# A change to a kernel

A Trainium2 kernel in Tile for eight cores. Each change is traced through the code before it is run; then its result is given, and at the end why.

## The inputs

From the reference program:

~~~python
kernel_name = 'mk_decoder_postln_d1_seqx_r8_c1697f'
~~~

The reference program's inputs, by name, type and shape, before any split over the cores:

~~~text
x: bfloat16 [8, 128, 128]
ctx_1024: bfloat16 [8, 128, 128]
mask_BxS2_ff0: bfloat16 [8, 128]
L0_attn_gate_w: bfloat16 [128, 1, 7]
L0_attn_gate_b: bfloat16 [128]
L0_attn_cand_w: bfloat16 [128, 1, 7]
L0_attn_cand_b: bfloat16 [128]
L0_attn_log_decay: bfloat16 [128]
L0_attn_out_w: bfloat16 [128, 128]
L0_attn_out_b: bfloat16 [128]
L0_attn_norm_w: bfloat16 [128]
L0_xattn_Wq: bfloat16 [128, 128]
L0_xattn_bq: bfloat16 [128]
L0_xattn_Wk: bfloat16 [128, 128]
L0_xattn_bk: bfloat16 [128]
L0_xattn_Wv: bfloat16 [128, 128]
L0_xattn_bv: bfloat16 [128]
L0_xattn_Wp: bfloat16 [128, 128]
L0_xattn_bp: bfloat16 [128]
L0_ffn_router_gate: bfloat16 [8, 128]
L0_ffn_w_gate: bfloat16 [8, 512, 128]
L0_ffn_router_up: bfloat16 [8, 128]
L0_ffn_w_up: bfloat16 [8, 512, 128]
L0_ffn_router_down: bfloat16 [8, 512]
L0_ffn_w_down: bfloat16 [8, 128, 512]
~~~

## The kernel

This version passes the check below.

~~~python
import math
import ml_dtypes
import numpy as np
from concourse import mybir
F32 = mybir.dt.float32
BF = mybir.dt.bfloat16
F16 = mybir.dt.float16
ALU = mybir.AluOpType
ACTF = mybir.ActivationFunctionType
AX = mybir.AxisListType
ET = mybir.EngineType
CAP = 3.3895e38
RMS_EPS = 1.1920929e-07
LN_EPS = 1e-05
C3 = ("core_a", "core_b", "hbm")
def input_shard_spec():
    return {
        "x": (C3, None, None),
        "ctx_1024": (C3, None, None),
        "mask_BxS2_ff0": (C3, None),
    }
def kernel(tc, ins, outs):
    nc = tc.nc
    out = outs[0]
    P = 128
    H = 16
    r = np.arange(P)
    d = r[None, :] - r[:, None]
    parts = [np.where(d > 0, -CAP, CAP), np.where(d < 0, -CAP, CAP), (r[:, None] // 8 == np.arange(H)[None, :])]
    cst = nc.inline_tensor(np.concatenate([np.asarray(a, np.float32) for a in parts], axis=1).astype(ml_dtypes.bfloat16), name="consts")
    cid = nc.inline_tensor(np.concatenate([np.eye(P), np.eye(P) - 1.0 / P], axis=1).astype(np.float32).astype(ml_dtypes.bfloat16), name="ident_c")
    with tc.sbuf_pool(name="c", bufs=1) as cp, tc.psum_pool(name="ps", bufs=8) as pp:
        def T(name, shape, dt=BF):
            return cp.tile(shape, dt, name=name)
        def PS(shape, dt=F32):
            return pp.tile(shape, dt, name="bank", tag="bank")
        xTp = T("xTp", [P, 160])
        xs_ = T("x_s", [P, P]); ctx = T("ctx", [P, P]); ow = T("ow", [P, P])
        con = T("con", [P, 2 * P + H]); idt = T("idt", [P, 2 * P])
        gw = T("gw", [P, 7]); cw = T("cw", [P, 7])
        gbr = T("gbr", [1, P]); cbr = T("cbr", [1, P])
        bvr = T("bvr", [1, P]); bpr = T("bpr", [1, P]); bqr = T("bqr", [1, P])
        ldec = T("ldec", [P, 1]); bk = T("bk", [P, 1]); obc = T("obc", [P, 1]); nwc = T("nwc", [P, 1]); bpl = T("bpl", [P, 1])
        wq = T("wq", [P, P]); wk = T("wk", [P, P]); wv = T("wv", [P, P]); wp = T("wp", [P, P])
        mcol = T("mcol", [P, 1]); mrow = T("mrow", [P, P])
        rgu = T("rgu", [16, P]); rdn = T("rdn", [8, 512])
        wg = [T("wg%d" % i, [P, 1024]) for i in range(4)]
        wu = [T("wu%d" % i, [P, 1024]) for i in range(4)]
        wd = [T("wd%d" % i, [P, 4, 512]) for i in range(2)]
        I = {k: v[tuple(slice(None) for _ in v.shape)] for k, v in ins.items()}
        row = lambda a: a.unsqueeze(0)
        col = lambda a: a.unsqueeze(1)
        sp, act, pool = nc.sync.dma_start, nc.scalar.dma_start, nc.gpsimd.dma_start
        ident = idt[:, 0:P]; cen = idt[:, P:2 * P]
        capq, capk = (con[:, P * i:P * i + P] for i in range(2))
        hm = con[:, 2 * P:2 * P + H]
        bI = lambda t, n: t.unsqueeze(1).to_broadcast([P, n, P])
        bW = lambda w, lo, n: w[:, lo:lo + n].unsqueeze(2).to_broadcast([P, n, P])
        SC = 1.0 / (8.0 ** 0.5)
        with tc.manual_schedule():
            sp(out=xs_[:], in_=I["x"][0])
            act(out=idt[:], in_=cid[:, :])
            nc.scalar.preload_act_table_set("exp_and_others")
            sp(out=gw[:], in_=I["L0_attn_gate_w"].rearrange("d o k -> d (o k)"))
            sp(out=cw[:], in_=I["L0_attn_cand_w"].rearrange("d o k -> d (o k)"))
            sp(out=ow[:], in_=I["L0_attn_out_w"])
            sp(out=nwc[:], in_=col(I["L0_attn_norm_w"]))
            sp(out=wq[:], in_=I["L0_xattn_Wq"])
            sp(out=obc[:], in_=col(I["L0_attn_out_b"]))
            sp(out=ctx[:], in_=I["ctx_1024"][0])
            sp(out=wk[:], in_=I["L0_xattn_Wk"])
            sp(out=wp[:], in_=I["L0_xattn_Wp"])
            sp(out=rgu[0:8, :], in_=I["L0_ffn_router_gate"])
            sp(out=rgu[8:16, :], in_=I["L0_ffn_router_up"])
            sp(out=bpl[:], in_=col(I["L0_xattn_bp"]))
            sp(out=bpr[:], in_=row(I["L0_xattn_bp"]))
            for i in range(4):
                nc.sync.dma_start_transpose(out=wg[i][:], in_=I["L0_ffn_w_gate"][2 * i:2 * i + 2].rearrange("e i h -> (e i) h"))
            for i in range(4):
                nc.sync.dma_start_transpose(out=wu[i][:], in_=I["L0_ffn_w_up"][2 * i:2 * i + 2].rearrange("e i h -> (e i) h"))
            for i in range(2):
                nc.sync.dma_start_transpose(out=wd[i][:], in_=I["L0_ffn_w_down"][4 * i:4 * i + 4].rearrange("e h i -> (e h) i"))
            pool(out=gbr[:], in_=row(I["L0_attn_gate_b"]))
            pool(out=cbr[:], in_=row(I["L0_attn_cand_b"]))
            pool(out=con[:], in_=cst[:, :])
            pool(out=ldec[:], in_=col(I["L0_attn_log_decay"]))
            pool(out=mrow[:], in_=I["mask_BxS2_ff0"].to_broadcast([P, P]))
            wz = T("wz", [P, 512])
            nc.vector.memset(wz[:], 0.0)
            nc.vector.memset(xTp[:, 0:16], 0.0)
            nc.vector.memset(xTp[:, 144:160], 0.0)
            ones = T("ones", [1, P]); halves = T("halves", [1, P])
            nhalf = T("nhalf", [P, 1], F32); epsq = T("epsq", [P, 1], F32)
            eps = T("eps", [P, 2], F32); ones32 = T("ones32", [1, P], F32); epc = T("epc", [1, 1], F32)
            nc.vector.memset(ones[:], 1.0)
            nc.vector.memset(halves[:], 0.5)
            nc.vector.memset(nhalf[:], -0.5)
            nc.vector.memset(epsq[:], LN_EPS)
            nc.vector.memset(eps[:, 0:1], RMS_EPS)
            nc.vector.memset(eps[:, 1:2], LN_EPS)
            nc.vector.memset(ones32[:], 1.0)
            nc.vector.memset(epc[:], math.sqrt(P * LN_EPS))
            vm = T("vm", [P, 17 * P])
            nc.vector.memset(vm[:], 0.0)
            onec = T("onec", [P, 2])
            nc.vector.memset(onec[:], 1.0)
            id16 = T("id16", [P, P], F16)
            def warm(n, w_=512):
                w = PS([P, 512])
                for _ in range(n):
                    nc.tensor.matmul(w[:, 0:w_], lhsT=wz[:, 0:P], rhs=wz[:, 0:w_], start=True, stop=True)
            S = [None] * 4; st = [None] * 4
            def qmask(j):
                S[j] = PS([P, 4, P])
                nc.tensor.matmul(S[j][:], lhsT=ident, rhs=bI(cmq[:], 4), start=True, stop=False)
            def kmask(j):
                st[j] = PS([P, 4, P])
                nc.tensor.matmul(st[j][:], lhsT=ident, rhs=bI(cmk[:], 4), start=True, stop=False)
            def rsqrt(dst, src, mul, eps_):
                t = T(dst.name + "_t", [P, 1], F32)
                nc.scalar.activation(t[:], src, ACTF.Ln, scale=mul, bias=eps_)
                return nc.scalar.activation(dst[:], t[:], ACTF.Exp, scale=-0.5)
            warm(5)
            xtp = PS([P, P], BF)
            nc.tensor.transpose(xtp[:], xs_[:], ident)
            gwh = T("gwh", [P, 7]); gwf = T("gwf", [P, 7], F32); cwf = T("cwf", [P, 7], F32); nwf = T("nwf", [P, 2], F32)
            dga = T("dga", [P, 4, P]); dgb = [T("dgb%d" % k, [P, P]) for k in range(3)]
            dca = T("dca", [P, 2, P]); dcb = T("dcb", [P, 4, P]); dcc = T("dcc", [P, P])
            xpT = T("xpT", [P, P], F16)
            owT = T("owT", [P, P]); ctxT = T("ctxT", [P, P]); own = T("own", [P, P], F16); inwc = T("inwc", [P, P], F16)
            xc = T("xc", [P, P], F32); xsq = T("xsq", [P, P], F32); ex2 = T("ex2", [P, 1], F32)
            wqc = T("wqc", [P, P], F16); wqn = T("wqn", [P, P], F16); owq = T("owq", [P, P], F16)
            bks = T("bks", [P, 1], F32); kT = T("kT", [P, P]); owTc = T("owTc", [P, P], F16)
            cmq = T("cmq", [P, P]); cmk = T("cmk", [P, P])
            tap = lambda k: xTp[:, 13 + k:13 + k + P]
            xT = xTp[:, 16:144]
            nc.vector.tensor_copy(xTp[:, 16:144], xtp[:])
            nc.vector.tensor_scalar(out=gwf[:], in0=gw[:], scalar1=0.5, scalar2=None, op0=ALU.mult)
            nc.vector.tensor_scalar(out=gwh[:], in0=gw[:], scalar1=0.5, scalar2=None, op0=ALU.mult)
            nc.vector.tensor_tensor(out=dga[:], in0=bI(ident, 4), in1=bW(gwh, 0, 4), op=ALU.mult)
            nc.vector.tensor_copy(cwf[:], cw[:])
            nc.vector.tensor_tensor(out=dca[:], in0=bI(ident, 2), in1=bW(cw, 4, 2), op=ALU.mult)
            nc.vector.tensor_copy(nwf[:, 0:1], nwc[:])
            nc.vector.tensor_copy(nwf[:, 1:2], obc[:])
            nc.vector.tensor_scalar(out=own[:], in0=ow[:], scalar1=nwf[:, 0:1], scalar2=0.5, op0=ALU.mult, op1=ALU.mult)
            nc.vector.tensor_scalar(out=xpT[:], in0=xtp[:], scalar1=nwf[:, 1:2], scalar2=None, op0=ALU.add)
            nc.vector.tensor_scalar(out=inwc[:], in0=cen, scalar1=nwf[:, 0:1], scalar2=None, op0=ALU.mult)
            nc.gpsimd.tensor_tensor(out=dcb[:], in0=bI(ident, 4), in1=bW(cw, 0, 4), op=ALU.mult)
            pool(out=mcol[:], in_=I["mask_BxS2_ff0"].rearrange("o s -> s o"))
            pool(out=bk[:], in_=col(I["L0_xattn_bk"]))
            pool(out=wv[:], in_=I["L0_xattn_Wv"])
            pool(out=bvr[:], in_=row(I["L0_xattn_bv"]))
            pool(out=bqr[:], in_=row(I["L0_xattn_bq"]))
            for k in range(3):
                nc.scalar.activation(dgb[k][:], ident, ACTF.Copy, scale=gwf[:, 4 + k:5 + k])
            nc.scalar.activation(dcc[:], ident, ACTF.Copy, scale=cwf[:, 6:7])
            conv = PS([P, 2, P]); xcp = PS([P, P]); trp = PS([P, P], BF); trc = PS([P, P], BF); wcp = PS([P, P]); ocp = PS([P, P])
            nc.tensor.matmul(conv[:, 0, :], lhsT=gbr[:], rhs=halves[:], start=True, stop=False)
            nc.tensor.matmul(conv[:, 1, :], lhsT=cbr[:], rhs=ones[:], start=False, stop=False)
            cv = lambda t, l, k, stop=False: nc.tensor.matmul(conv[:, t, :], lhsT=l, rhs=tap(k), start=False, stop=stop)
            nc.tensor.matmul(xcp[:], lhsT=xT, rhs=cen, start=True, stop=True)
            warm(1)
            cv(0, dgb[0][:], 4)
            nc.tensor.transpose(trp[:], ow[:], ident)
            cv(0, dgb[1][:], 5)
            for k in range(4):
                cv(0, dga[:, k, :], k)
            cv(0, dgb[2][:], 6)
            nc.tensor.matmul(wcp[:], lhsT=cen, rhs=wq[:], start=True, stop=True)
            for k in range(4):
                cv(1, dcb[:, k, :], k)
            for k in range(2):
                cv(1, dca[:, k, :], 4 + k)
            cv(1, dcc[:], 6, True)
            nc.tensor.transpose(trc[:], ctx[:], ident)
            nc.tensor.matmul(ocp[:], lhsT=own[:], rhs=cen, start=True, stop=True)
            decay = T("decay", [P, 1], F32)
            nc.scalar.activation(xsq[:], xcp[:], ACTF.Square, accum_out=ex2[:])
            nc.scalar.activation(owT[:], trp[:], ACTF.Copy, scale=0.5)
            nc.scalar.activation(decay[:], ldec[:], ACTF.Exp)
            nc.scalar.copy(xc[:], xcp[:])
            nc.scalar.copy(wqc[:], wcp[:])
            th = T("th", [P, 2, P], F32)
            nc.scalar.activation(th[:], conv[:], ACTF.Tanh)
            nc.scalar.preload_act_table_set("natural_log_exp_and_others")
            nc.vector.tensor_tensor(out=cmq[:], in0=capq, in1=mrow[:], op=ALU.min)
            nc.vector.tensor_copy(id16[:], ident)
            nc.vector.tensor_copy(ctxT[:], trc[:])
            kp = PS([P, P]); vp = PS([P, P])
            awx = PS([P, 2, P]); awp = awx[:, 0, :]; xwp = awx[:, 1, :]
            nc.tensor.matmul(awp, lhsT=own[:], rhs=wqc[:], start=True, stop=True)
            nc.tensor.matmul(xwp, lhsT=xT, rhs=wqc[:], start=True, stop=True)
            nc.tensor.matmul(kp[:], lhsT=wk[:], rhs=ctxT[:], start=True, stop=True)
            gated = T("gated", [P, P], F32)
            nc.vector.scalar_tensor_tensor(out=gated[:], in0=th[:, 0, :], scalar=1.0, in1=th[:, 1, :], op0=ALU.add, op1=ALU.mult)
            hT = T("hT", [P, P])
            nc.vector.tensor_tensor_scan(out=hT[:], data0=decay[:].to_broadcast([P, P]), data1=gated[:], initial=0.0, op0=ALU.mult, op1=ALU.add)
            nc.vector.tensor_copy(owTc[:], ocp[:])
            nc.vector.tensor_scalar(out=bks[:], in0=bk[:], scalar1=SC, scalar2=None, op0=ALU.mult)
            nc.vector.tensor_scalar(out=kT[:], in0=kp[:], scalar1=SC, scalar2=bks[:], op0=ALU.mult, op1=ALU.add)
            nc.vector.tensor_scalar(out=wqn[:], in0=wqc[:], scalar1=nwf[:, 0:1], scalar2=None, op0=ALU.mult)
            ya = PS([P, P]); yb = PS([P, P])
            nc.tensor.matmul(ya[:], lhsT=xpT[:], rhs=ident, start=True, stop=False)
            nc.tensor.matmul(yb[:], lhsT=xpT[:], rhs=inwc[:], start=True, stop=False)
            qmask(0)
            nc.tensor.matmul(ya[:], lhsT=hT[:], rhs=owT[:], start=False, stop=True)
            nc.tensor.matmul(yb[:], lhsT=hT[:], rhs=owTc[:], start=False, stop=True)
            rwp = PS([P, 16 + P], BF); rtp = rwp[:, 0:16]; wpTp = rwp[:, 16:16 + P]
            rT = T("rT", [P, 16]); wpT = T("wpT", [P, P], F32); rc = T("rc", [P, 16], F32); bp32 = T("bp32", [P, 1], F32)
            nc.tensor.transpose(rtp, rgu[:], ident[0:16, 0:16])
            nc.tensor.transpose(wpTp, wp[:], ident)
            qmask(1)
            sq = T("sq", [P, P], F32); ss = T("ss", [P, 1], F32); rr = T("rr", [P, 1], F32)
            nc.scalar.activation(sq[:], ya[:], ACTF.Square, accum_out=ss[:])
            rsqrt(rr, ss[:], 1.0 / P, eps[:, 0:1])
            xW = T("xW", [P, P], F16); ync = T("ync", [P, P], F32)
            scr = T("scr", [P, P], F32); scr2 = T("scr2", [P, P], F32)
            c2 = T("c2", [P, 1], F32); d2 = T("d2", [P, 1], F32)
            nc.vector.scalar_tensor_tensor(out=scr[:], in0=yb[:], scalar=2.0, in1=xc[:], op0=ALU.mult, op1=ALU.mult, accum_out=d2[:])
            nc.vector.tensor_copy(ync[:], yb[:])
            nc.vector.tensor_tensor(out=cmk[:], in0=capk, in1=mcol[:].to_broadcast([P, P]), op=ALU.min)
            nc.vector.scalar_tensor_tensor(out=scr2[:], in0=yb[:], scalar=1.0, in1=ync[:], op0=ALU.mult, op1=ALU.mult, accum_out=c2[:])
            nc.vector.tensor_copy(owq[:], awp)
            v1 = T("v1", [P, 2], F32); rs1 = T("rs1", [P, 1], F32)
            nc.vector.tensor_scalar(out=v1[:, 0:1], in0=c2[:], scalar1=rr[:], scalar2=d2[:], op0=ALU.mult, op1=ALU.add)
            nc.vector.tensor_scalar(out=v1[:, 1:2], in0=v1[:, 0:1], scalar1=rr[:], scalar2=ex2[:], op0=ALU.mult, op1=ALU.add)
            qw = T("qw", [P, P], F16)
            k16 = [T("k16_%d" % j, [P, 4, P]) for j in range(4)]
            for j in range(4):
                nc.gpsimd.tensor_tensor(out=k16[j][:], in0=bI(kT[:], 4), in1=bW(hm, 4 * j, 4), op=ALU.mult)
            pool(out=rdn[:], in_=I["L0_ffn_router_down"])
            nc.scalar.copy(rT[:], rtp)
            nc.scalar.copy(xW[:], xwp)
            nc.scalar.copy(wpT[:], wpTp)
            yrp = PS([P, P + 16]); ywp = yrp[:, 0:P]; rcp = yrp[:, P:P + 16]
            nc.tensor.matmul(ywp, lhsT=xpT[:], rhs=wqn[:], start=True, stop=False)
            nc.tensor.matmul(rcp, lhsT=cen, rhs=rT[:], start=False, stop=False)
            nc.tensor.matmul(ywp, lhsT=hT[:], rhs=owq[:], start=False, stop=True)
            kmask(0)
            qmask(2)
            kmask(1)
            nc.tensor.matmul(vp[:], lhsT=ctxT[:], rhs=wv[:], start=True, stop=False)
            nc.tensor.matmul(vp[:], lhsT=ones[:], rhs=bvr[:], start=False, stop=True)
            nc.scalar.copy(rc[:], rcp)
            nc.vector.scalar_tensor_tensor(out=qw[:], in0=ywp, scalar=rr[:], in1=xW[:], op0=ALU.mult, op1=ALU.add)
            rsqrt(rs1, v1[:, 1:2], 1.0 / P, eps[:, 1:2])
            nc.scalar.preload_act_table_set("exp_and_others")
            nc.scalar.copy(bp32[:], bpl[:])
            vdst = vm[:, 0:16 * 136].rearrange("p (h c) -> p h c", c=136)[:, :, 0:8]
            nc.vector.tensor_copy(vdst, vp[:].rearrange("p (h c) -> p h c", c=8))
            dr = T("dr", [P, P], F16)
            nc.vector.tensor_scalar(out=dr[:], in0=ident, scalar1=rs1[:], scalar2=None, op0=ALU.mult)
            kmask(2)
            qmask(3)
            nm = [T("nm%d" % j, [P, 4]) for j in range(4)]
            pT = [T("pT%d" % j, [P, 4, P]) for j in range(4)]
            qp = PS([P, P])
            nc.tensor.matmul(qp[:], lhsT=bqr[:], rhs=ones[:], start=True, stop=False)
            nc.tensor.matmul(qp[:], lhsT=qw[:], rhs=dr[:], start=False, stop=True)
            qT = T("qT", [P, P])
            wsum = T("wsum", [P, 1], F32); wpc = T("wpc", [P, P], F16); bsum = T("bsum", [1, 1], F32); bpc = T("bpc", [1, P], F16)
            nc.vector.tensor_copy(qT[:], qp[:])
            z1 = T("z1", [P, P], F32); x1 = T("x1", [P, P], F16)
            nc.vector.scalar_tensor_tensor(out=z1[:], in0=ync[:], scalar=rr[:], in1=xc[:], op0=ALU.mult, op1=ALU.add)
            def kq(j):
                for hh in range(4):
                    nc.tensor.matmul(st[j][:, hh, :], lhsT=k16[j][:, hh, :], rhs=qT[:], start=False, stop=False)
            def scores(j):
                nc.tensor.matmul(S[j][:], lhsT=qT[:], rhs=k16[j][:], start=False, stop=True)
            def expo(j):
                for hh in range(4):
                    nc.tensor.matmul(st[j][:, hh, :], lhsT=nm[j][:, hh:hh + 1].to_broadcast([P, P]), rhs=ident, start=False, stop=(hh == 3))
                nc.scalar.activation(pT[j][:], st[j][:], ACTF.Exp)
            rec = T("rec", [P, H], F32); rex = T("rex", [P, H, 8], F16)
            def totals(j):
                for hh in range(4):
                    t = sums[j // 3]; c = (4 * j + hh) % 12
                    nc.tensor.matmul(t[:, c:c + 1], lhsT=pT[j][:, hh, :], rhs=onec[:, 0:1], start=True, stop=True)
            def attend(j):
                for hh in range(4):
                    h = 4 * j + hh
                    nc.tensor.matmul(av[:], lhsT=vm[:, h * P:(h + 1) * P], rhs=pT[j][:, hh, :], start=(h == 0), stop=(h == 15))
            def recips(lo, n, t):
                nc.vector.reciprocal(rec[:, lo:lo + n], t[:])
                nc.vector.tensor_copy(rex[:, lo:lo + n, :], rec[:, lo:lo + n].unsqueeze(2).to_broadcast([P, n, 8]))
            scores(0)
            scores(1)
            kq(0)
            scores(2)
            scores(3)
            for j in range(4):
                nc.vector.tensor_reduce(out=nm[j][:], in_=S[j][:], axis=AX.X, op=ALU.max, negate=True)
            expo(0)
            kq(1)
            expo(1)
            kmask(3)
            kq(2)
            expo(2)
            kq(3)
            wrp = PS([P, 32]); wrh = T("wrh", [P, 16], F16); wrl = T("wrl", [P, 16], F16); bpR = T("bpR", [1, 16], F32)
            nc.tensor.matmul(wrp[:, 0:16], lhsT=wpT[:], rhs=rc[:], start=True, stop=True)
            nc.tensor.matmul(wrp[0:1, 16:32], lhsT=bp32[:], rhs=rc[:], start=True, stop=True)
            nc.vector.tensor_scalar(out=x1[:], in0=z1[:], scalar1=rs1[:], scalar2=None, op0=ALU.mult)
            nc.vector.tensor_copy(wrh[:], wrp[:, 0:16])
            nc.vector.tensor_copy(bpR[:], wrp[0:1, 16:32])
            nc.vector.tensor_tensor(out=wrl[:], in0=wrp[:, 0:16], in1=wrh[:], op=ALU.subtract)
            nc.vector.tensor_reduce(out=wsum[:], in_=wp[:], axis=AX.X, op=ALU.add)
            nc.vector.tensor_scalar(out=wsum[:], in0=wsum[:], scalar1=1.0 / P, scalar2=None, op0=ALU.mult)
            nc.vector.tensor_scalar(out=wpc[:], in0=wp[:], scalar1=wsum[:], scalar2=None, op0=ALU.subtract)
            nc.vector.tensor_reduce(out=bsum[:], in_=bpr[:], axis=AX.X, op=ALU.add)
            nc.vector.tensor_scalar(out=bsum[:], in0=bsum[:], scalar1=1.0 / P, scalar2=None, op0=ALU.mult)
            nc.vector.tensor_scalar(out=bpc[:], in0=bpr[:], scalar1=bsum[:], scalar2=None, op0=ALU.subtract)
            expo(3)
            av = PS([P, P]); sums = [PS([P, 12]), PS([P, 4])]
            totals(0)
            attend(0)
            totals(1)
            attend(1)
            x1Tp = PS([P, P], F16); x1T = T("x1T", [P, P], F16)
            nc.tensor.transpose(x1Tp[:], x1[:], id16[:])
            nc.scalar.copy(x1T[:], x1Tp[:])
            totals(2)
            attend(2)
            z2 = PS([P, P + 4]); z2t = PS([P, P]); lg = PS([P, 2, 8]); lgf = lg[:].rearrange("p r e -> p (r e)")
            nc.tensor.matmul(z2[:, 0:P], lhsT=id16[:], rhs=x1[:], start=True, stop=False)
            nc.tensor.matmul(z2t[:], lhsT=x1[:], rhs=id16[:], start=True, stop=False)
            totals(3)
            attend(3)
            recips(0, 12, sums[0])
            recips(12, 4, sums[1])
            nc.tensor.matmul(lgf, lhsT=x1T[:], rhs=rT[:], start=True, stop=False)
            nc.tensor.matmul(z2[:, P:P + 1], lhsT=ones32[:], rhs=epc[:], start=False, stop=False)
            nc.tensor.matmul(z2[:, 0:P], lhsT=ones[:], rhs=bpc[:], start=False, stop=False)
            nc.tensor.matmul(z2t[:], lhsT=bpc[:], rhs=ones[:], start=False, stop=False)
            nc.tensor.matmul(lgf, lhsT=ones32[:], rhs=bpR[:], start=False, stop=False)
            avs = T("avs", [P, P], F32); oT = T("oT", [P, P], F16); rB = PS([P, P])
            nc.scalar.copy(avs[:], av[:])
            nc.tensor.matmul(rB[:], lhsT=rex[:].rearrange("p h c -> p (h c)"), rhs=id16[:], start=True, stop=True)
            nc.vector.tensor_tensor(out=oT[:], in0=rB[:], in1=avs[:], op=ALU.mult)
            warm(1)
            nc.tensor.matmul(z2[:, 0:P], lhsT=oT[:], rhs=wpc[:], start=False, stop=True)
            nc.tensor.matmul(lgf, lhsT=oT[:], rhs=wrh[:], start=False, stop=False)
            nc.tensor.matmul(lgf, lhsT=oT[:], rhs=wrl[:], start=False, stop=True)
            nc.tensor.matmul(z2t[:], lhsT=wpc[:], rhs=oT[:], start=False, stop=True)
            rtd = PS([P, 32], BF); rTd = T("rTd", [P, 32])
            for c in range(4):
                nc.tensor.transpose(rtd[:, 8 * c:8 * c + 8], rdn[:, c * P:(c + 1) * P], ident[0:8, 0:8])
            warm(4)
            z2h = T("z2h", [P, P], F16)
            sq2 = T("sq2", [P, P + 1], F32); ss2 = T("ss2", [P, 1], F32); rsh = T("rsh", [P, 1], F32)
            nc.scalar.activation(sq2[:], z2[:, 0:P + 1], ACTF.Square, scale=2.0 / math.sqrt(P), accum_out=ss2[:])
            nc.gpsimd.tensor_tensor(out=rsh[:], in0=ss2[:], in1=nhalf[:], op=ALU.pow)
            nc.scalar.copy(z2h[:], z2t[:])
            m8 = T("m8", [P, 2, 8], F32); hs = T("hs", [P, 2, 1], F32); df = T("df", [P, 2, 8], F32)
            tr = T("tr", [P, 2, 8], F32); mk = T("mk", [P, 2, 8], F32); mkr = T("mkr", [P, 2, 8], F32); pm = T("pm", [P, 2, 8], F16)
            for r_ in range(2):
                nc.vector.max(out=m8[:, r_, :], in_=lg[:, r_, :])
            nc.vector.tensor_tensor(out=hs[:], in0=m8[:, :, 0:1], in1=m8[:, :, 1:2], op=ALU.add)
            nc.vector.tensor_tensor(out=mk[:], in0=lg[:], in1=m8[:, :, 1:2].to_broadcast([P, 2, 8]), op=ALU.is_ge)
            nc.vector.scalar_tensor_tensor(out=df[:], in0=lg[:], scalar=2.0, in1=hs[:].to_broadcast([P, 2, 8]), op0=ALU.mult, op1=ALU.subtract)
            nc.scalar.activation(tr[:], df[:], ACTF.Tanh, scale=rsh[:])
            nc.scalar.copy(rTd[:], rtd[:])
            nc.vector.tensor_scalar(out=mkr[:], in0=mk[:], scalar1=rsh[:], scalar2=None, op0=ALU.mult)
            nc.vector.scalar_tensor_tensor(out=pm[:], in0=tr[:], scalar=1.0, in1=mkr[:], op0=ALU.add, op1=ALU.mult)
            every = T("every", [P, 8, P])
            with tc.collective(replica_groups=[list(range(8))], shared_outs=[every[:]], sems=1) as cc:
                gp = [PS([P, 2, P]) for _ in range(2)]
                tg = T("tg", [P, 4, P], F32); sg = T("sg", [P, 4, P], F32)
                xeT = {}
                def expand(lo, n):
                    cB = PS([P, n, P])
                    x = T("xe%d" % lo, [P, n, P], F16)
                    for q in range(n):
                        i = lo + q
                        nc.tensor.matmul(cB[:, q, :], lhsT=pm[:, i // 8, i % 8:i % 8 + 1].to_broadcast([P, P]), rhs=id16[:], start=True, stop=True)
                        xeT[i] = x[:, q, :]
                    nc.vector.tensor_tensor(out=x[:], in0=cB[:], in1=bI(z2h[:], n), op=ALU.mult)
                wsl = lambda w, e, c: w[e // 2][:, (e % 2) * 512 + c * P:(e % 2) * 512 + (c + 1) * P]
                def gate(lo, n):
                    for e in range(lo, lo + n):
                        for c in range(4):
                            nc.tensor.matmul(gp[c // 2][:, c % 2, :], lhsT=wsl(wg, e, c), rhs=xeT[e], start=(e == 0 and c % 2 == 0), stop=(e == 7 and c % 2 == 1))
                expand(0, 2)
                expand(2, 3)
                expand(5, 3)
                x2f = T("x2f", [P, P], F32)
                gate(0, 2)
                expand(8, 4)
                gate(2, 3)
                expand(12, 4)
                gate(5, 3)
                nc.vector.tensor_scalar(out=x2f[:], in0=z2[:, 0:P], scalar1=rsh[:], scalar2=2.0, op0=ALU.mult, op1=ALU.mult)
                for b in range(2):
                    h2 = slice(2 * b, 2 * b + 2)
                    nc.scalar.activation(tg[:, h2, :], gp[b][:], ACTF.Tanh, scale=0.5)
                    nc.vector.scalar_tensor_tensor(out=sg[:, h2, :], in0=tg[:, h2, :], scalar=1.0, in1=gp[b][:], op0=ALU.add, op1=ALU.mult)
                nc.scalar.preload_act_table_set("natural_log_exp_and_others")
                it = [T("it%d" % c, [P, P]) for c in range(4)]
                u = [PS([P, P]) for c in range(4)]
                for c in range(4):
                    for e in range(4):
                        nc.tensor.matmul(u[c][:], lhsT=wsl(wu, e, c), rhs=xeT[8 + e], start=(e == 0), stop=False)
                for c in range(4):
                    for e in range(4, 8):
                        nc.tensor.matmul(u[c][:], lhsT=wsl(wu, e, c), rhs=xeT[8 + e], start=False, stop=(e == 7))
                    nc.vector.scalar_tensor_tensor(out=it[c][:], in0=u[c][:], scalar=0.5, in1=sg[:, c, :], op0=ALU.mult, op1=ALU.mult)
                dC = PS([P, 3, P]); dA = PS([P, 2, P]); dB = PS([P, 3, P]); lgd = PS([P, 8])
                def downC(c):
                    nc.tensor.matmul(dC[:], lhsT=it[c][:], rhs=wd[1][:, c, P:512], start=(c == 0), stop=(c == 3))
                def downA(c):
                    nc.tensor.matmul(dA[:], lhsT=it[c][:], rhs=wd[0][:, c, 0:256], start=(c == 0), stop=(c == 3))
                def downB(c):
                    nc.tensor.matmul(dB[:, 0:2, :], lhsT=it[c][:], rhs=wd[0][:, c, 256:512], start=(c == 0), stop=False)
                    nc.tensor.matmul(dB[:, 2, :], lhsT=it[c][:], rhs=wd[1][:, c, 0:P], start=False, stop=(c == 3))
                downC(0)
                downC(1)
                downC(2)
                for c in range(4):
                    nc.tensor.matmul(lgd[:], lhsT=it[c][:], rhs=rTd[:, 8 * c:8 * c + 8], start=(c == 0), stop=(c == 3))
                downC(3)
                for c in range(4):
                    downA(c)
                for c in range(4):
                    downB(c)
                m8d = T("m8d", [P, 8], F32); nmd = T("nmd", [P, 1], F32); exd = T("exd", [P, 8], F32); pd = T("pd", [P, 8], F32)
                nc.vector.tensor_reduce(out=nmd[:], in_=lgd[:], axis=AX.X, op=ALU.max, negate=True)
                nc.vector.max(out=m8d[:], in_=lgd[:])
                nc.scalar.activation(exd[:], lgd[:], ACTF.Exp, bias=nmd[:])
                sd = T("sd", [P, 1], F32); nv = T("nv", [P, 1], F32)
                nc.vector.scalar_tensor_tensor(out=pd[:], in0=lgd[:], scalar=m8d[:, 1:2], in1=exd[:], op0=ALU.is_ge, op1=ALU.mult, accum_out=sd[:])
                ep3 = T("ep3", [P, 1], F32); x2s = T("x2s", [P, P], F16)
                nc.gpsimd.tensor_tensor(out=x2s[:], in0=x2f[:], in1=sd[:].to_broadcast([P, P]), op=ALU.mult)
                nc.gpsimd.tensor_tensor(out=nv[:], in0=sd[:], in1=epsq[:], op=ALU.mult)
                nc.gpsimd.tensor_tensor(out=ep3[:], in0=nv[:], in1=sd[:], op=ALU.mult)
                ddA = T("ddA", [P, 2, P]); ddB = T("ddB", [P, 3, P]); ddC = [T("ddC%d" % e, [P, P]) for e in range(3)]
                z3 = PS([P, P])
                for e in range(3):
                    nc.scalar.activation(ddC[e][:], dC[:, e, :], ACTF.Copy, scale=pd[:, 5 + e:6 + e])
                nc.vector.tensor_tensor(out=ddA[:], in0=dA[:], in1=pd[:, 0:2].unsqueeze(2).to_broadcast([P, 2, P]), op=ALU.mult)
                nc.vector.tensor_tensor(out=ddB[:], in0=dB[:], in1=pd[:, 2:5].unsqueeze(2).to_broadcast([P, 3, P]), op=ALU.mult)
                nc.tensor.matmul(z3[:], lhsT=ident, rhs=ddC[0][:], start=True, stop=False)
                nc.tensor.matmul(z3[:], lhsT=id16[:], rhs=x2s[:], start=False, stop=False)
                nc.tensor.matmul(z3[:], lhsT=ident, rhs=ddC[1][:], start=False, stop=False)
                for e in range(2):
                    nc.tensor.matmul(z3[:], lhsT=ident, rhs=ddA[:, e, :], start=False, stop=False)
                nc.tensor.matmul(z3[:], lhsT=ident, rhs=ddC[2][:], start=False, stop=False)
                for e in range(3):
                    nc.tensor.matmul(z3[:], lhsT=ident, rhs=ddB[:, e, :], start=False, stop=(e == 2))
                st3 = T("st3", [P, 6], F32); mv3 = T("mv3", [P, 2], F32); rs3 = T("rs3", [P, 1], F32)
                nc.vector.bn_stats(out=st3[:], in_=z3[:])
                nc.vector.bn_aggr(out=mv3[:], in_=st3[:])
                rsqrt(rs3, mv3[:, 1:2], 1.0, ep3[:])
                o = T("o", [P, P])
                nc.vector.tensor_scalar(out=o[:], in0=z3[:], scalar1=mv3[:, 0:1], scalar2=rs3[:], op0=ALU.subtract, op1=ALU.mult)
                (recv,) = cc.sems
                cc.remote_dma_broadcast_einops(every[:], o[:], remote_sem=recv, repeat="R p f -> S p R f")
                cc.wait_inc(recv, 16, acquire=[every[:]])
        nc.sync.dma_start(out=out.rearrange("b s d -> s b d"), in_=every[:])
~~~

## The check

Each version is built for the chip and then run in the instruction-level simulator with its race detector on. The run must end, and the outputs must be finite and agree with the reference within bounds. A version can fail by a data race, a semaphore race, a deadlock, NaN or inf, wrong values, a read of memory that it has not written, or a refusal by the build. The simulator fills memory that was never written with NaN and refuses most reads of bytes that still belong to an earlier tile. Tile gives a tile its slot at its first write; tiles of one tag take their slots in the order in which the code first writes them, while other ready work may be reordered; a deadlock over slots is found when the kernel is built.

## Change 1, to the kernel above

~~~diff
--- before.py
+++ after.py
@@ -39,7 +39,7 @@
         con = T("con", [P, 2 * P + H]); idt = T("idt", [P, 2 * P])
         gw = T("gw", [P, 7]); cw = T("cw", [P, 7])
         gbr = T("gbr", [1, P]); cbr = T("cbr", [1, P])
-        bvr = T("bvr", [1, P]); bpr = T("bpr", [1, P]); bqr = T("bqr", [1, P])
+        bvr = T("bvr", [1, P]); bqr = T("bqr", [1, P])
         ldec = T("ldec", [P, 1]); bk = T("bk", [P, 1]); obc = T("obc", [P, 1]); nwc = T("nwc", [P, 1]); bpl = T("bpl", [P, 1])
         wq = T("wq", [P, P]); wk = T("wk", [P, P]); wv = T("wv", [P, P]); wp = T("wp", [P, P])
         mcol = T("mcol", [P, 1]); mrow = T("mrow", [P, P])
@@ -73,7 +73,6 @@
             sp(out=rgu[0:8, :], in_=I["L0_ffn_router_gate"])
             sp(out=rgu[8:16, :], in_=I["L0_ffn_router_up"])
             sp(out=bpl[:], in_=col(I["L0_xattn_bp"]))
-            sp(out=bpr[:], in_=row(I["L0_xattn_bp"]))
             for i in range(4):
                 nc.sync.dma_start_transpose(out=wg[i][:], in_=I["L0_ffn_w_gate"][2 * i:2 * i + 2].rearrange("e i h -> (e i) h"))
             for i in range(4):
@@ -131,7 +130,7 @@
             xc = T("xc", [P, P], F32); xsq = T("xsq", [P, P], F32); ex2 = T("ex2", [P, 1], F32)
             wqc = T("wqc", [P, P], F16); wqn = T("wqn", [P, P], F16); owq = T("owq", [P, P], F16)
             bks = T("bks", [P, 1], F32); kT = T("kT", [P, P]); owTc = T("owTc", [P, P], F16)
-            cmq = T("cmq", [P, P]); cmk = T("cmk", [P, P])
+            cmq = T("cmq", [P, P]); cmk = T("cmk", [P, P]); mcf = T("mcf", [P, 1], F32)
             tap = lambda k: xTp[:, 13 + k:13 + k + P]
             xT = xTp[:, 16:144]
             nc.vector.tensor_copy(xTp[:, 16:144], xtp[:])
@@ -146,8 +145,8 @@
             nc.vector.tensor_scalar(out=xpT[:], in0=xtp[:], scalar1=nwf[:, 1:2], scalar2=None, op0=ALU.add)
             nc.vector.tensor_scalar(out=inwc[:], in0=cen, scalar1=nwf[:, 0:1], scalar2=None, op0=ALU.mult)
             nc.gpsimd.tensor_tensor(out=dcb[:], in0=bI(ident, 4), in1=bW(cw, 0, 4), op=ALU.mult)
+            pool(out=bk[:], in_=col(I["L0_xattn_bk"]))
             pool(out=mcol[:], in_=I["mask_BxS2_ff0"].rearrange("o s -> s o"))
-            pool(out=bk[:], in_=col(I["L0_xattn_bk"]))
             pool(out=wv[:], in_=I["L0_xattn_Wv"])
             pool(out=bvr[:], in_=row(I["L0_xattn_bv"]))
             pool(out=bqr[:], in_=row(I["L0_xattn_bq"]))
@@ -186,7 +185,7 @@
             nc.vector.tensor_tensor(out=cmq[:], in0=capq, in1=mrow[:], op=ALU.min)
             nc.vector.tensor_copy(id16[:], ident)
             nc.vector.tensor_copy(ctxT[:], trc[:])
-            kp = PS([P, P]); vp = PS([P, P])
+            kp = PS([P, P])
             awx = PS([P, 2, P]); awp = awx[:, 0, :]; xwp = awx[:, 1, :]
             nc.tensor.matmul(awp, lhsT=own[:], rhs=wqc[:], start=True, stop=True)
             nc.tensor.matmul(xwp, lhsT=xT, rhs=wqc[:], start=True, stop=True)
@@ -210,6 +209,7 @@
             nc.tensor.transpose(rtp, rgu[:], ident[0:16, 0:16])
             nc.tensor.transpose(wpTp, wp[:], ident)
             qmask(1)
+            qmask(2)
             sq = T("sq", [P, P], F32); ss = T("ss", [P, 1], F32); rr = T("rr", [P, 1], F32)
             nc.scalar.activation(sq[:], ya[:], ACTF.Square, accum_out=ss[:])
             rsqrt(rr, ss[:], 1.0 / P, eps[:, 0:1])
@@ -218,7 +218,7 @@
             c2 = T("c2", [P, 1], F32); d2 = T("d2", [P, 1], F32)
             nc.vector.scalar_tensor_tensor(out=scr[:], in0=yb[:], scalar=2.0, in1=xc[:], op0=ALU.mult, op1=ALU.mult, accum_out=d2[:])
             nc.vector.tensor_copy(ync[:], yb[:])
-            nc.vector.tensor_tensor(out=cmk[:], in0=capk, in1=mcol[:].to_broadcast([P, P]), op=ALU.min)
+            nc.vector.tensor_scalar(out=cmk[:], in0=capk, scalar1=mcf[:], scalar2=None, op0=ALU.min)
             nc.vector.scalar_tensor_tensor(out=scr2[:], in0=yb[:], scalar=1.0, in1=ync[:], op0=ALU.mult, op1=ALU.mult, accum_out=c2[:])
             nc.vector.tensor_copy(owq[:], awp)
             v1 = T("v1", [P, 2], F32); rs1 = T("rs1", [P, 1], F32)
@@ -232,36 +232,36 @@
             nc.scalar.copy(rT[:], rtp)
             nc.scalar.copy(xW[:], xwp)
             nc.scalar.copy(wpT[:], wpTp)
-            yrp = PS([P, P + 16]); ywp = yrp[:, 0:P]; rcp = yrp[:, P:P + 16]
+            nc.scalar.copy(mcf[:], mcol[:])
+            side = PS([P, 3 * P + 16]); ywp = side[:, 0:P]; vp = side[:, P:2 * P]; qp = side[:, 2 * P:3 * P]; rcp = side[:, 3 * P:3 * P + 16]
             nc.tensor.matmul(ywp, lhsT=xpT[:], rhs=wqn[:], start=True, stop=False)
             nc.tensor.matmul(rcp, lhsT=cen, rhs=rT[:], start=False, stop=False)
-            nc.tensor.matmul(ywp, lhsT=hT[:], rhs=owq[:], start=False, stop=True)
+            nc.tensor.matmul(vp, lhsT=ctxT[:], rhs=wv[:], start=False, stop=False)
             kmask(0)
-            qmask(2)
             kmask(1)
-            nc.tensor.matmul(vp[:], lhsT=ctxT[:], rhs=wv[:], start=True, stop=False)
-            nc.tensor.matmul(vp[:], lhsT=ones[:], rhs=bvr[:], start=False, stop=True)
+            nc.tensor.matmul(ywp, lhsT=hT[:], rhs=owq[:], start=False, stop=False)
+            nc.tensor.matmul(vp, lhsT=ones[:], rhs=bvr[:], start=False, stop=False)
             nc.scalar.copy(rc[:], rcp)
             nc.vector.scalar_tensor_tensor(out=qw[:], in0=ywp, scalar=rr[:], in1=xW[:], op0=ALU.mult, op1=ALU.add)
             rsqrt(rs1, v1[:, 1:2], 1.0 / P, eps[:, 1:2])
             nc.scalar.preload_act_table_set("exp_and_others")
             nc.scalar.copy(bp32[:], bpl[:])
             vdst = vm[:, 0:16 * 136].rearrange("p (h c) -> p h c", c=136)[:, :, 0:8]
-            nc.vector.tensor_copy(vdst, vp[:].rearrange("p (h c) -> p h c", c=8))
+            nc.vector.tensor_copy(vdst, vp.rearrange("p (h c) -> p h c", c=8))
             dr = T("dr", [P, P], F16)
             nc.vector.tensor_scalar(out=dr[:], in0=ident, scalar1=rs1[:], scalar2=None, op0=ALU.mult)
+            qmask(3)
             kmask(2)
-            qmask(3)
             nm = [T("nm%d" % j, [P, 4]) for j in range(4)]
             pT = [T("pT%d" % j, [P, 4, P]) for j in range(4)]
-            qp = PS([P, P])
-            nc.tensor.matmul(qp[:], lhsT=bqr[:], rhs=ones[:], start=True, stop=False)
-            nc.tensor.matmul(qp[:], lhsT=qw[:], rhs=dr[:], start=False, stop=True)
+            nc.tensor.matmul(qp, lhsT=bqr[:], rhs=ones[:], start=False, stop=False)
+            nc.tensor.matmul(qp, lhsT=qw[:], rhs=dr[:], start=False, stop=True)
             qT = T("qT", [P, P])
-            wsum = T("wsum", [P, 1], F32); wpc = T("wpc", [P, P], F16); bsum = T("bsum", [1, 1], F32); bpc = T("bpc", [1, P], F16)
-            nc.vector.tensor_copy(qT[:], qp[:])
+            wsum = T("wsum", [P, 1], F32); wpc = T("wpc", [P, P], F16); bpc = T("bpc", [1, P], F16)
+            nc.vector.tensor_copy(qT[:], qp)
             z1 = T("z1", [P, P], F32); x1 = T("x1", [P, P], F16)
             nc.vector.scalar_tensor_tensor(out=z1[:], in0=ync[:], scalar=rr[:], in1=xc[:], op0=ALU.mult, op1=ALU.add)
+            nc.vector.tensor_reduce(out=wsum[:], in_=wp[:], axis=AX.X, op=ALU.add)
             def kq(j):
                 for hh in range(4):
                     nc.tensor.matmul(st[j][:, hh, :], lhsT=k16[j][:, hh, :], rhs=qT[:], start=False, stop=False)
@@ -288,32 +288,29 @@
             kq(0)
             scores(2)
             scores(3)
+            kmask(3)
             for j in range(4):
                 nc.vector.tensor_reduce(out=nm[j][:], in_=S[j][:], axis=AX.X, op=ALU.max, negate=True)
             expo(0)
             kq(1)
             expo(1)
-            kmask(3)
             kq(2)
             expo(2)
             kq(3)
-            wrp = PS([P, 32]); wrh = T("wrh", [P, 16], F16); wrl = T("wrl", [P, 16], F16); bpR = T("bpR", [1, 16], F32)
-            nc.tensor.matmul(wrp[:, 0:16], lhsT=wpT[:], rhs=rc[:], start=True, stop=True)
-            nc.tensor.matmul(wrp[0:1, 16:32], lhsT=bp32[:], rhs=rc[:], start=True, stop=True)
             nc.vector.tensor_scalar(out=x1[:], in0=z1[:], scalar1=rs1[:], scalar2=None, op0=ALU.mult)
-            nc.vector.tensor_copy(wrh[:], wrp[:, 0:16])
-            nc.vector.tensor_copy(bpR[:], wrp[0:1, 16:32])
-            nc.vector.tensor_tensor(out=wrl[:], in0=wrp[:, 0:16], in1=wrh[:], op=ALU.subtract)
-            nc.vector.tensor_reduce(out=wsum[:], in_=wp[:], axis=AX.X, op=ALU.add)
-            nc.vector.tensor_scalar(out=wsum[:], in0=wsum[:], scalar1=1.0 / P, scalar2=None, op0=ALU.mult)
-            nc.vector.tensor_scalar(out=wpc[:], in0=wp[:], scalar1=wsum[:], scalar2=None, op0=ALU.subtract)
-            nc.vector.tensor_reduce(out=bsum[:], in_=bpr[:], axis=AX.X, op=ALU.add)
-            nc.vector.tensor_scalar(out=bsum[:], in0=bsum[:], scalar1=1.0 / P, scalar2=None, op0=ALU.mult)
-            nc.vector.tensor_scalar(out=bpc[:], in0=bpr[:], scalar1=bsum[:], scalar2=None, op0=ALU.subtract)
+            nc.vector.scalar_tensor_tensor(out=wpc[:], in0=wsum[:].to_broadcast([P, P]), scalar=-1.0 / P, in1=wp[:], op0=ALU.mult, op1=ALU.add)
             expo(3)
             av = PS([P, P]); sums = [PS([P, 12]), PS([P, 4])]
             totals(0)
             attend(0)
+            wrp = PS([P, 32 + P]); wrh = T("wrh", [P, 16], F16); wrl = T("wrl", [P, 16], F16); bpR = T("bpR", [1, 16], F32)
+            nc.tensor.matmul(wrp[:, 0:16], lhsT=wpT[:], rhs=rc[:], start=True, stop=True)
+            nc.tensor.matmul(wrp[0:1, 16:32], lhsT=bp32[:], rhs=rc[:], start=True, stop=True)
+            nc.tensor.matmul(wrp[0:1, 32:32 + P], lhsT=bpl[:], rhs=cen, start=True, stop=True)
+            nc.scalar.copy(bpc[:], wrp[0:1, 32:32 + P])
+            nc.vector.tensor_copy(wrh[:], wrp[:, 0:16])
+            nc.vector.tensor_copy(bpR[:], wrp[0:1, 16:32])
+            nc.vector.tensor_tensor(out=wrl[:], in0=wrp[:, 0:16], in1=wrh[:], op=ALU.subtract)
             totals(1)
             attend(1)
             x1Tp = PS([P, P], F16); x1T = T("x1T", [P, P], F16)
@@ -404,14 +401,14 @@
                     for e in range(4, 8):
                         nc.tensor.matmul(u[c][:], lhsT=wsl(wu, e, c), rhs=xeT[8 + e], start=False, stop=(e == 7))
                     nc.vector.scalar_tensor_tensor(out=it[c][:], in0=u[c][:], scalar=0.5, in1=sg[:, c, :], op0=ALU.mult, op1=ALU.mult)
-                dC = PS([P, 3, P]); dA = PS([P, 2, P]); dB = PS([P, 3, P]); lgd = PS([P, 8])
+                dC = PS([P, 3, P]); dA = PS([P, 3, P]); dB = PS([P, 2, P]); lgd = PS([P, 8])
                 def downC(c):
                     nc.tensor.matmul(dC[:], lhsT=it[c][:], rhs=wd[1][:, c, P:512], start=(c == 0), stop=(c == 3))
                 def downA(c):
-                    nc.tensor.matmul(dA[:], lhsT=it[c][:], rhs=wd[0][:, c, 0:256], start=(c == 0), stop=(c == 3))
+                    nc.tensor.matmul(dA[:], lhsT=it[c][:], rhs=wd[0][:, c, 0:384], start=(c == 0), stop=(c == 3))
                 def downB(c):
-                    nc.tensor.matmul(dB[:, 0:2, :], lhsT=it[c][:], rhs=wd[0][:, c, 256:512], start=(c == 0), stop=False)
-                    nc.tensor.matmul(dB[:, 2, :], lhsT=it[c][:], rhs=wd[1][:, c, 0:P], start=False, stop=(c == 3))
+                    nc.tensor.matmul(dB[:, 0, :], lhsT=it[c][:], rhs=wd[0][:, c, 384:512], start=(c == 0), stop=False)
+                    nc.tensor.matmul(dB[:, 1, :], lhsT=it[c][:], rhs=wd[1][:, c, 0:P], start=False, stop=(c == 3))
                 downC(0)
                 downC(1)
                 downC(2)
@@ -432,20 +429,20 @@
                 nc.gpsimd.tensor_tensor(out=x2s[:], in0=x2f[:], in1=sd[:].to_broadcast([P, P]), op=ALU.mult)
                 nc.gpsimd.tensor_tensor(out=nv[:], in0=sd[:], in1=epsq[:], op=ALU.mult)
                 nc.gpsimd.tensor_tensor(out=ep3[:], in0=nv[:], in1=sd[:], op=ALU.mult)
-                ddA = T("ddA", [P, 2, P]); ddB = T("ddB", [P, 3, P]); ddC = [T("ddC%d" % e, [P, P]) for e in range(3)]
+                ddA = T("ddA", [P, 3, P]); ddB = T("ddB", [P, 2, P]); ddC = [T("ddC%d" % e, [P, P]) for e in range(3)]
                 z3 = PS([P, P])
                 for e in range(3):
                     nc.scalar.activation(ddC[e][:], dC[:, e, :], ACTF.Copy, scale=pd[:, 5 + e:6 + e])
-                nc.vector.tensor_tensor(out=ddA[:], in0=dA[:], in1=pd[:, 0:2].unsqueeze(2).to_broadcast([P, 2, P]), op=ALU.mult)
-                nc.vector.tensor_tensor(out=ddB[:], in0=dB[:], in1=pd[:, 2:5].unsqueeze(2).to_broadcast([P, 3, P]), op=ALU.mult)
+                nc.vector.tensor_tensor(out=ddA[:], in0=dA[:], in1=pd[:, 0:3].unsqueeze(2).to_broadcast([P, 3, P]), op=ALU.mult)
+                nc.vector.tensor_tensor(out=ddB[:], in0=dB[:], in1=pd[:, 3:5].unsqueeze(2).to_broadcast([P, 2, P]), op=ALU.mult)
                 nc.tensor.matmul(z3[:], lhsT=ident, rhs=ddC[0][:], start=True, stop=False)
                 nc.tensor.matmul(z3[:], lhsT=id16[:], rhs=x2s[:], start=False, stop=False)
                 nc.tensor.matmul(z3[:], lhsT=ident, rhs=ddC[1][:], start=False, stop=False)
-                for e in range(2):
+                for e in range(3):
                     nc.tensor.matmul(z3[:], lhsT=ident, rhs=ddA[:, e, :], start=False, stop=False)
                 nc.tensor.matmul(z3[:], lhsT=ident, rhs=ddC[2][:], start=False, stop=False)
-                for e in range(3):
-                    nc.tensor.matmul(z3[:], lhsT=ident, rhs=ddB[:, e, :], start=False, stop=(e == 2))
+                for e in range(2):
+                    nc.tensor.matmul(z3[:], lhsT=ident, rhs=ddB[:, e, :], start=False, stop=(e == 1))
                 st3 = T("st3", [P, 6], F32); mv3 = T("mv3", [P, 2], F32); rs3 = T("rs3", [P, 1], F32)
                 nc.vector.bn_stats(out=st3[:], in_=z3[:])
                 nc.vector.bn_aggr(out=mv3[:], in_=st3[:])
~~~

### Trace

1. The hunks in order.
 - `bpr` and its load are dropped.
 - `mcf` ([P,1], fp32) is added.
 - The `bk` and `mcol` loads swap places on the Pool queue.
 - The bank tile `vp` is dropped, and `qmask(2)` moves up behind `qmask(1)`.
 - `cmk` is made by `tensor_scalar` from `mcf`, which ScalarE fills from `mcol`.
 - `yrp`, `vp` and `qp` merge into `side` [P, 400]; start and stop flags change; `qmask(3)` precedes `kmask(2)`.
 - `bsum` is dropped, the `wsum` reduction moves up, and `wpc` becomes one instruction.
 - `kmask(3)` moves behind `scores(3)`. `wrp` grows to 160 columns, moves behind `attend(0)` and also yields `bpc`.
 - `dA`/`ddA` take three experts, `dB`/`ddB` two.

2. Dropped names. `bpr` was read only by the `bsum` reduction and the old `bpc`, and both are gone. `bsum` has no reader left. `vp` is now an AP, and its readers use `vp` and `vp.rearrange(...)`; `qp` is read bare in `tensor_copy(qT[:], qp)`. No stale name remains.

3. `mcf`. The writer is `nc.scalar.copy(mcf[:], mcol[:])`, issued later in the text than the DVE line that reads it. Does the DVE read come before any write? In text order, `cmk` stands at `tensor_scalar(out=cmk[:], in0=capk, scalar1=mcf[:]...)`, in the block before `k16`. The copy stands after `nc.scalar.copy(wpT[:], wpTp)`, which follows the `k16` loop. So the trace meets the read first.

4. Is there an earlier writer of `mcf`? The name occurs at its `T("mcf", ...)` declaration, at the `cmk` line and at the copy. No memset or DMA touches it. Dependencies are tracked per instruction through tile access history, so a read traced before the write gets no read-after-write edge. The later copy instead gets a write-after-read edge and waits for `cmk`. The tile also has no slot contents at that point, since a slot is given at the first write. The text order is therefore decisive: `cmk` reads 4 bytes per partition that nothing wrote.

5. Could scheduling rescue it? The code is inside `tc.manual_schedule()`, and reordering respects the recorded edges in any case; the only edge between the two orders the read ahead of the write. The old line read `mcol`, filled by the pool DMA far earlier, so the old version lacked this gap.

6. `side` bits. 400 fp32 columns are 1600 B of 2048. `ywp` with `start=True` clears the bank. `rcp`, `vp` and later `qp` first arrive with bits clear and overwrite, then `ywp`, `vp` and `qp` add on their second matmul. The Trainium skill's PSUM page gives this idiom for groups on disjoint columns. No second `start=True` touches the bank, so the sums hold. Reads by ACT and DVE between PE writes are within one tile, where same-bank pairs are serialized.

7. Slots. At `qmask(2)` the live tiles are `awx`, `ya`, `yb`, `S0`, `rwp`, `S1`, `S2`: seven, with `kp` freed by `kT`. `side` makes eight. `st0` and `st1` can take the slots of `ya` (freed by Square, its one reader) and `rwp` (freed by its two copies); `S3` and `st2` those of `yb` and `awx`, freed by `scr2`, `owq` and `xW`. Then S0 to S3, st0 to st2 and `side` fill exactly eight. `kmask(3)` comes after the scores, when the `qT` copy has released `side`. None of those releases needs a later PE instruction, so the count closes.

8. Next tiles. `sums[0]`, `av`, `wrp`, `x1Tp` can take the four S slots after the reductions. `z2`, `z2t`, `sums[1]`, `lg` can take the st slots after the four Exps. `rB` and `warm(1)` take those of `wrp` and `x1Tp`, released by `wrl` and `x1T`. No cycle is seen.

9. `wrp`. Each of its three matmuls is complete in itself with `start=True`; clearing bits keeps data, so columns 0:16 survive. `bpl` [P,1] against `cen` gives bp minus its mean in [1,P], as the old `bpc` did; 127/128 and -1/128 are exact in bf16. ScalarE may read PSUM.

10. `wpc` = `wsum * (-1/P) + wp`, with `wsum` reduced earlier on DVE from the loaded `wp`. It equals the old subtraction up to rounding.

11. Experts. `dA` holds columns 0:384 (experts 0, 1, 2), scaled by `pd[:, 0:3]`. `dB[:, 0, :]` takes expert 3 with start at c=0; `dB[:, 1, :]` takes expert 4 and overwrites clear bits at c=0, adds at c=1 to 3. `pd[:, 3:5]` matches, `ddC` keeps 5 to 7, and z3 adds all eight, stopping at e=1.

12. Weighing. Steps 6 to 11 close. Step 3 stays open on every schedule: `cmk` consumes `mcf` before its only write, and it runs ahead of every use of `cmk` in `kmask`. The forecast is an unwritten read, reported before any value could be compared.

Verdict before the run: it reads memory that it has not written, or goes out of bounds (chance of passing: 4 in 100).

### Result

The version read memory that it had not written, or went out of bounds.

~~~text
concourse.bass_interp.WorkerFailure: Worker process crashed during simulation: 1 (exit code 1), 2 (exit code 1), 3 (exit code 1), 4 (exit code 1), 5 (exit code 1), 6 (exit code 1), 7 (exit code 1), 8 (exit code 1)
Worker 1 raised RuntimeError: Attempt to read data for sbuf tensor mcf_226 (id: 79) accessed memory that's uninitialized
(The other workers' errors are in this exception's `raised`, and on stderr.)
~~~

## Trying a fix

Steps 3 and 4 found this fault. The tensor `mcf_226` (id 79) in worker 1's message is `mcf`, read by the `cmk` line before its only writer. The repair puts the copy from `mcol` ahead of that read; directly after `rsqrt(rr, ...)` keeps the fp32 scalar form.

~~~diff
--- before.py
+++ after.py
@@ -214,4 +214,5 @@
             nc.scalar.activation(sq[:], ya[:], ACTF.Square, accum_out=ss[:])
             rsqrt(rr, ss[:], 1.0 / P, eps[:, 0:1])
+            nc.scalar.copy(mcf[:], mcol[:])
             xW = T("xW", [P, P], F16); ync = T("ync", [P, P], F32)
             scr = T("scr", [P, P], F32); scr2 = T("scr2", [P, P], F32)
@@ -233,5 +234,4 @@
             nc.scalar.copy(xW[:], xwp)
             nc.scalar.copy(wpT[:], wpTp)
-            nc.scalar.copy(mcf[:], mcol[:])
             side = PS([P, 3 * P + 16]); ywp = side[:, 0:P]; vp = side[:, P:2 * P]; qp = side[:, 2 * P:3 * P]; rcp = side[:, 3 * P:3 * P + 16]
             nc.tensor.matmul(ywp, lhsT=xpT[:], rhs=wqn[:], start=True, stop=False)
~~~

The copy now precedes `cmk`, so the read gets its dependency. ScalarE waits there for the `mcol` load, which needs nothing from the later ScalarE or PE work, so no cycle arises. At `kmask(2)` the banks are S0 to S3, st0 to st2 and `side`, exactly eight, and `side` is released before `kmask(3)`. The remaining risk is a fault the crash hid, such as reads of `rcp` and `vp` before any stop in that bank. Chance of passing: 86 in 100.

The patched version stopped with an error in the simulator.

~~~text
concourse.bass_interp.WorkerFailure: Worker process crashed during simulation: 1 (exit code 1), 2 (exit code 1), 3 (exit code 1), 4 (exit code 1), 5 (exit code 1), 6 (exit code 1), 7 (exit code 1), 8 (exit code 1)
Worker 1 raised RuntimeError: Attempt to read from psum tensor bank_357 but that data is in the middle of an accumulation group.
(The other workers' errors are in this exception's `raised`, and on stderr.)
~~~

### A second try, on top of the first

The first try's cause was right: the `mcf` read is gone, and a fault that it hid now shows. Worker 1 refuses a read of PSUM tensor `bank_357` inside an open accumulation group. That tile is likely `side`: its group opens at the first `ywp` matmul, and the change turned the stops of `ywp` and `vp` to `stop=False`, leaving one only at the second `qp` matmul. `rc`, `qw` and `vdst` are read before that, and `qw` feeds it. The old `rcp`, closed by the stop of `ywp` in the same bank, shows one stop suffices. So the last matmul before the reads, `vp` with `bvr`, must stop. `qp` then opens its own group with `start=True`, which clears bits but keeps data. This preserves the merged bank.

~~~diff
--- before.py
+++ after.py
@@ -241,5 +241,5 @@
             kmask(1)
             nc.tensor.matmul(ywp, lhsT=hT[:], rhs=owq[:], start=False, stop=False)
-            nc.tensor.matmul(vp, lhsT=ones[:], rhs=bvr[:], start=False, stop=False)
+            nc.tensor.matmul(vp, lhsT=ones[:], rhs=bvr[:], start=False, stop=True)
             nc.scalar.copy(rc[:], rcp)
             nc.vector.scalar_tensor_tensor(out=qw[:], in0=ywp, scalar=rr[:], in1=xW[:], op0=ALU.mult, op1=ALU.add)
@@ -255,5 +255,5 @@
             nm = [T("nm%d" % j, [P, 4]) for j in range(4)]
             pT = [T("pT%d" % j, [P, 4, P]) for j in range(4)]
-            nc.tensor.matmul(qp, lhsT=bqr[:], rhs=ones[:], start=False, stop=False)
+            nc.tensor.matmul(qp, lhsT=bqr[:], rhs=ones[:], start=True, stop=False)
             nc.tensor.matmul(qp, lhsT=qw[:], rhs=dr[:], start=False, stop=True)
             qT = T("qT", [P, P])
~~~

Reads of `rcp`, `ywp` and `vp` now follow a stop, and `qp` has a start and a stop of its own. By then the other three sums are complete, so cleared bits cost nothing. The risk is the order inside the bank: the reads must wait for the `bvr` matmul, and `qp` for the reads. Tile serializes two engines on one bank of a tile, which gives both. Slots do not change, and `wrp` already uses several starts. Chance of passing: 86 in 100.

The patched version passed the check.

The run confirms both repairs together on the simulator; the patched version was not run on a chip. The moved copy cures the `mcf` fault. The flag edit closes the group before the reads and gives `qp` its own, but changes no sum: it only meets the simulator's rule on open groups and cures no wrong value. The second try's words that `rc`, `qw` and `vdst` are read mean the reads of `rcp`, `ywp` and `vp` that fill them. Neither flag was tested alone, so the need for `start=True` on `qp` is unproven. Nothing the change set out to do is given up: the merged bank stays.

## Why change 1 failed

Tile derives dependencies from the accesses in code order, so a read traced before the first write waits for nothing. Before the change the `cmk` line read `mcol`, whose DMA stands earlier in the code.

The runs showed a second fault. The simulator refuses a PSUM read of columns that belong to a still open accumulation group, even if those columns have had their last matmul. `ywp` and `vp` had these stops before the change: `stop=True` on their second matmuls protected the reads. The move of the copy alone was therefore not enough, as the first try showed.

On a chip (not run) the order would be the same: leftover SBUF bytes would enter the `min`, and `cmk` could be wrong for every `kmask`. The code order settles this, so the risk of harm is real. The open group is different: the Trainium skill's PSUM page states that the hardware allows a synchronised read of a partial sum and that the stop flag has no observable effect.

The trace in hindsight. Step 3 found the read ahead of the copy, and step 4 decided it by excluding any other writer. Step 6 counted the bits of `side` rightly but passed over the stops: it accepted reads between the matmuls because the engines are serialized, and the first try's run refused such a read. Step 12 was therefore wrong to count step 6 as closed for this check.

Recounts agree: `side` has 3 * 128 + 16 = 400 columns, 1600 of 2048 B; `wrp` has 32 + 128 = 160. S0 to S3, st0 to st2 and `side` make eight banks.

The result bears out the forecast in step 12. Since a deadlock over slots is found at the build, the accepted build bears out steps 7 and 8 in that no slot cycle exists. The patched version keeps the merged `side` and its outputs agreed with the reference, so the sums of the merged layout now stand checked, with `qp` opening a group of its own. The sums of steps 9 to 11 are checked by the same run.

To carry over. When an edit redirects an operand to a new staging tile, check that the instruction filling it precedes the first reader in the code, since Tile derives the dependency from that order. When it merges accumulation groups into one bank, check also that a stop precedes each read: the simulator requires it, though the hardware allows a synchronised read of a partial sum.
